# A change to a kernel

A Trainium2 kernel in Tile for eight cores. Each change is traced through the code before it is run; then its result is given, and at the end why.

## The inputs

From the reference program:

~~~python
kernel_name = 'mk_prb_d2_jaxref_r8_9c1601'
~~~

The reference program's inputs, by name, type and shape, before any split over the cores:

~~~text
L0_attn_hidden_states: bfloat16 [2, 1024, 256]
L0_attn_q_w: bfloat16 [256, 256]
L0_attn_q_b: bfloat16 [256]
L0_attn_k_w: bfloat16 [256, 256]
L0_attn_k_b: bfloat16 [256]
L0_attn_v_w: bfloat16 [256, 256]
L0_attn_v_b: bfloat16 [256]
L0_attn_o_w: bfloat16 [256, 256]
L0_attn_o_b: bfloat16 [256]
L0_ffn_W_up: bfloat16 [1024, 256]
L0_ffn_W_gate: bfloat16 [1024, 256]
L0_ffn_W_down: bfloat16 [256, 1024]
L1_attn_q_w: bfloat16 [256, 256]
L1_attn_k_w: bfloat16 [256, 256]
L1_attn_v_w: bfloat16 [256, 256]
L1_attn_q_b: bfloat16 [256]
L1_attn_k_b: bfloat16 [256]
L1_attn_v_b: bfloat16 [256]
L1_attn_out_w: bfloat16 [256, 256]
L1_attn_out_b: bfloat16 [256]
L1_ffn_SU_ug: bfloat16 [256]
L1_ffn_SU_dp: bfloat16 [1024]
L1_ffn_Wscale_ug: bfloat16 [2048]
L1_ffn_Wscale_dp: bfloat16 [256]
L1_ffn_W_up: bfloat16 [1024, 256]
L1_ffn_W_gate: bfloat16 [1024, 256]
L1_ffn_W_down: bfloat16 [256, 1024]
~~~

## The kernel

This version passes the check below. Parts that the changes do not touch are left out, as marked.

~~~python
import ml_dtypes
import numpy as np
from concourse import mybir
import concourse.bass as bass
AF = mybir.ActivationFunctionType
OP = mybir.AluOpType
AX = mybir.AxisListType
BF = mybir.dt.bfloat16
F32 = mybir.dt.float32
ALL = ("core_a", "core_b", "hbm")
GROUPS = [list(range(8))]
def input_shard_spec():
    spec = {"L0_attn_hidden_states": ("core_a", ("core_b", "hbm"), None)}
    for n in ("L0_attn_q_w", "L0_attn_k_w", "L0_attn_v_w", "L0_attn_o_w",
              "L1_attn_q_w", "L1_attn_k_w", "L1_attn_v_w", "L1_attn_out_w",
              "L0_ffn_W_up", "L0_ffn_W_gate",
              "L1_ffn_W_up", "L1_ffn_W_gate", "L1_ffn_W_down"):
        spec[n] = (ALL, None)
    spec["L0_ffn_W_down"] = (None, ALL)
    spec["L1_ffn_Wscale_dp"] = (ALL,)
    return spec
def _hadamard(n):
    h = np.ones((1, 1), np.float32)
    while h.shape[0] < n:
        h = np.block([[h, h], [h, -h]])
    return h.astype(np.float32)
def kernel(tc, ins, outs):
    nc = tc.nc
    V, S, G, PE, SP = nc.vector, nc.scalar, nc.gpsimd, nc.tensor, nc.sync
    out = outs[0]
    of = out[:, :, :].flatten_outer_dims()
    p = np.arange(128)
    h128 = _hadamard(128)
    eye = np.eye(128, dtype=np.float32)
    blk = (p[:, None] // 16 == p[None, :] // 16).astype(np.float32)
    cst_a = nc.inline_tensor(np.concatenate([eye, -eye], 1).astype(ml_dtypes.bfloat16), name="cst_a")
    sel = np.zeros((128, 2, 128), np.float32)
    for jp in range(2):
        for c in range(4):
            for d in range(16):
                sel[16 * (4 * jp + c) + d, jp, 32 * c + d] = 1.0
    cst_b = nc.inline_tensor(np.concatenate([blk, h128, -h128, sel.reshape(128, 256)], 1).astype(ml_dtypes.bfloat16), name="cst_b")
    inv = 1.0 / 10000.0 ** (np.arange(0, 16, 2, dtype=np.float32) / 16)
    ang = np.arange(1024, dtype=np.float32)[None, :] * inv[p % 8][:, None].astype(np.float32)
    sgn = np.where(p % 16 < 8, -1.0, 1.0)[:, None]
    rope = np.zeros((128, 4, 2, 256), np.float32)
    rope[:, :, 0, :] = np.cos(ang).reshape(128, 4, 256)
    rope[:, :, 1, :] = (np.sin(ang) * sgn).reshape(128, 4, 256)
    rope_d = nc.inline_tensor(rope.transpose(1, 0, 2, 3).copy(), name="rope_tab")
    ET = mybir.EngineType
    with tc.sbuf_pool(name="sb", bufs=1) as sb, \
            tc.manual_schedule(engines={ET.PE, ET.Activation, ET.DVE, ET.Pool, ET.SP}):
        def T(shape, dt, name):
            return sb.tile(shape, dt, name=name)
        def mm(o, l, r, first, last=False):
            PE.matmul(o, lhsT=l, rhs=r, start=first, stop=last, skip_group_check=True)
        def fl(ap):
            return ap.rearrange("p a b -> p (a b)")
        LQ, LK, SHIFT = 745.0, 330.0, 45.0
        gshape = {"efl": [128, 8, 6], "ekr": [128, 8, 512], "easum": [128, 8, 3], "e0": [128, 8, 8, 32], "e2u": [128, 8, 256], "e2g": [128, 8, 256],
                  "ekv": [128, 8, 34], "e2b": [128, 8, 256], "e1": [128, 12, 8, 32], "e3a": [128, 8, 512], "ek0": [128, 8, 256],
                  "ev": [128, 8, 512], "ek1": [128, 8, 256], "e3b": [128, 8, 256], "fin0": [128, 8, 256],
                  "fin1": [128, 8, 256], "fin2": [128, 8, 256]}
        gat = {n: T(sh, F32 if n in ("easum", "ekv", "efl") else BF, n) for n, sh in gshape.items()}
        cctx = tc.collective(replica_groups=GROUPS, shared_outs=[t[:] for t in gat.values()], sems=len(gat))
        cc = cctx.__enter__()
        gsem = dict(zip(gat, cc.sems))
        def bcast(n, src, pat="R p f -> S p R f", dst=None):
            dst = gat[n][:] if dst is None else dst
            cc.remote_dma_broadcast_einops(dst, src, remote_sem=gsem[n], repeat=pat)
            cc.wait_inc(gsem[n], 16, acquire=[dst])
        u0 = T([128, 3, 256], BF, "u0")
        SP.dma_start(out=u0[:, 0, :], in_=ins["L0_ffn_W_up"][:, :])
        SP.dma_start(out=u0[:, 1, :], in_=ins["L0_ffn_W_gate"][:, :])
        SP.dma_start(out=u0[:, 2, :].rearrange("p (t e) -> p t e", t=2),
                     in_=ins["L0_ffn_W_down"][:, :].rearrange("(t p) e -> p t e", p=128))
        ca = T([128, 256], BF, "ca")
        SP.dma_start(out=ca[:], in_=cst_a[:, :])
        wn0 = T([128, 256], BF, "wn0")
        x = T([128, 2, 256], BF, "x")
        SP.dma_start(out=x[:], in_=ins["L0_attn_hidden_states"][0, :, :].rearrange("(t p) d -> p t d", p=128))
        for i, n in enumerate(("q", "k", "v", "o")):
            (SP, SP, G, G)[i].dma_start(out=wn0[32 * i:32 * i + 32, :], in_=ins[f"L0_attn_{n}_w"][:, :])
        cbm = T([128, 640], BF, "cbm")
        ident, nident = ca[:, 0:128], ca[:, 128:256]
        mask, had, nhad = cbm[:, 0:128], cbm[:, 128:256], cbm[:, 256:384]
        rowb = T([128, 8, 256], BF, "rowb")
        V.memset(rowb[:], 0.0)
        rows = {}
        for i, n in enumerate(("L0_attn_k_b", "L0_attn_v_b", "L0_attn_q_b", "L0_attn_o_b", "L1_attn_k_b",
                               "L1_attn_v_b", "L1_attn_q_b", "L1_attn_out_b")):
            rows[n] = rowb[:, i, :]
        def row_dma(n):
            SP.dma_start(out=rows[n][0:1, :], in_=ins[n][:].unsqueeze(0))
        for n in ("L0_attn_k_b", "L0_attn_v_b", "L0_attn_q_b"):
            row_dma(n)
        wn1 = T([128, 256], BF, "wn1")
        for i, n in enumerate(("q", "k", "v", "out")):
            SP.dma_start(out=wn1[32 * i:32 * i + 32, :], in_=ins[f"L1_attn_{n}_w"][:, :])
        u1 = T([128, 2, 256], BF, "u1")
        brA = T([12, 128], BF, "brA")
        SP.dma_start(out=cbm[:], in_=cst_b[:, :])
        SP.dma_start(out=brA[2:4, :], in_=ins["L1_ffn_SU_ug"][:].rearrange("(t p) -> t p", t=2))
        SP.dma_start(out=brA[4:12, :], in_=ins["L1_ffn_SU_dp"][:].rearrange("(t p) -> t p", t=8))
        SP.dma_start(out=u1[:, 0, :], in_=ins["L1_ffn_W_up"][:, :])
        SP.dma_start(out=u1[:, 1, :], in_=ins["L1_ffn_W_gate"][:, :])
        for n in ("L0_attn_o_b", "L1_attn_k_b", "L1_attn_q_b", "L1_attn_v_b"):
            row_dma(n)
        pid_sp = SP.partition_id()
        cs = T([128, 2, 256], F32, "cs")
        pos = SP.snap(pid_sp % 4)
        SP.dma_start(out=cs[:].unsqueeze(0).rearrange("a p b c -> p a b c"),
                     in_=rope_d[bass.ds(pos, 1), :, :, :].rearrange("a p b c -> p a b c"))
        d1 = T([32, 1024], BF, "d1")
        SP.dma_start(out=d1[:], in_=ins["L1_ffn_W_down"][:, :])
        dsc = T([32, 1], BF, "dsc")
        SP.dma_start(out=dsc[:], in_=ins["L1_ffn_Wscale_dp"][:].unsqueeze(1))
        row_dma("L1_attn_out_b")
        wrm = T([128, 512], BF, "wrm")
        V.memset(wrm[:], 0.0)
        ones = T([128, 256], BF, "ones")
        V.memset(ones[:], 0.0)
        V.memset(ones[0:1, :], 1.0)
        rsw = T([128, 2, 256], BF, "rsw")
        V.memset(rsw[:], 0.0)
# ... lines 126 to 142 left out
        psa = tc.psum_pool(name="psa", bufs=1)
        pa = psa.__enter__()
        nps = [0]
        def PS(bank, shape, dt, name):
            nps[0] += 1
            return pa.tile(shape, dt, name=name, tag=f"p{nps[0]}", bufs=1, offset=2048 * bank)
        def warm(n, cols=512, bank=7):
            w = PS(bank, [128, 512], F32, "w")
            for _ in range(n):
                mm(w[:, 0:cols], wrm[:, 0:128], wrm[:, 0:cols], True, True)
        asum = T([128, 3], F32, "asum")
        ajunk = T([128, 3, 256], BF, "ajunk")
# ... lines 155 to 159 left out
        def ln_stat(src, tag, t):
            if t == 0:
                ln[tag] = (T([128, 2, 2], F32, f"mv{tag}"), T([128, 2], F32, f"ve{tag}"), T([128, 2], F32, f"rs{tag}"))
            mv, ve, rs = ln[tag]
            st = T([128, 6], F32, f"st{tag}{t}")
            V.bn_stats(out=st[:], in_=src[t])
            V.bn_aggr(out=mv[:, t, :], in_=st[:])
            V.tensor_scalar(ve[:, t:t + 1], mv[:, t, 1:2], 1e-5, None, OP.add)
            G.tensor_tensor(rs[:, t:t + 1], ve[:, t:t + 1], pwr[:, 0:1], OP.pow)
        def ln_apply(src, tag, mid=None):
            mv, _, rs = ln[tag]
            xn = T([128, 2, 256], BF, f"xn{tag}")
            xt = T([128, 2, 256], BF, f"xt{tag}")
            pt = [PS((3, 4)[kt], [128, 2, 128], BF, f"pt{tag}{kt}") for kt in range(2)]
            for t in range(2):
                V.tensor_scalar(xn[:, t, :], src[t], mv[:, t, 0:1], rs[:, t:t + 1], OP.subtract, OP.mult)
                for kt in range(2):
                    PE.transpose(pt[kt][:, t, :], xn[:, t, 128 * kt:128 * kt + 128], ident)
                if t == 0 and mid:
                    mid()
            S.copy(xt[:, 0, :], fl(pt[0][:]))
            V.tensor_copy(xt[:, 1, :], fl(pt[1][:]))
            return xt
        xs = [x[:, t, :] for t in range(2)]
        warm(6)
        pw0 = PS(0, [128, 2, 128], BF, "pw0")
        for kt in range(2):
            PE.transpose(pw0[:, kt, :], wn0[:, 128 * kt:128 * kt + 128], ident)
        wt0 = T([128, 256], BF, "wt0")
        S.copy(wt0[:], fl(pw0[:]))
# ... lines 190 to 193 left out
        ln_stat(xs, "0", 1)
        warm(1)
        pas = PS(1, [128, 24], F32, "pas")
        mm(pas[:], onesf[:], fl(easum[:]), True, True)
        warm(5)
        tsum = T([128, 3], F32, "tsum")
        V.tensor_reduce(tsum[:], pas[:].rearrange("p (r c) -> p c r", c=3), AX.X, OP.add)
        scl = T([128, 3], F32, "scl")
        V.tensor_scalar(scl[:], tsum[:], 1.0 / 262144.0, 1e-8, OP.mult, OP.add)
        thr = T([128, 2, 3], F32, "thr")
        V.tensor_scalar(thr[:, 0, :], scl[:], 0.5, None, OP.mult)
# ... lines 205 to 209 left out
        def quant_a(i, bank):
            V.tensor_scalar(tq[:, i, 0, :], u0[:, i, :], thr[:, 0, i:i + 1], None, OP.is_gt)
            V.tensor_scalar(tq[:, i, 1, :], u0[:, i, :], thr[:, 1, i:i + 1], None, OP.is_lt)
            pw2 = qps[i] = PS(bank, [128, 2, 128], F32, "pw2")
            for h in range(2):
                mm(pw2[:, h, :], tq[:, i, 0, 128 * h:128 * h + 128], ident, h == 0)
                mm(pw2[:, h, :], tq[:, i, 1, 128 * h:128 * h + 128], nident, False, True)
        def quant_b(i):
            S.copy(wt2[:, i, :], fl(qps[i][:]))
            if i < 2:
                bcast(("e2u", "e2g")[i], wt2[:, i, :])
# ... lines 221 to 229 left out
        def ffn0_mm(i, fp, bank):
            pf = PS(bank, [128, 2, 256], F32, "pf")
            for f in range(2):
                for kt in range(2):
                    mm(pf[:, f, :], e2[i][:, 2 * fp + f, kt, :], xt0[:, kt, :], kt == 0 and f == 0, kt == 1)
            return pf
        ups = {}
        def ffn0_up(fp, bank):
            pf = ffn0_mm(0, fp, bank)
            S.activation(th[:, fp, :], fl(pf[:]), AF.Tanh, scale=hs0)
            ups[fp] = pf
        def ffn0_ta(fp):
            V.scalar_tensor_tensor(ta[:, fp, :], th[:, fp, :], 1.0, fl(ups[fp][:]), OP.add, OP.mult)
        def ffn0_gate_a(fp, bank):
            pf = ffn0_mm(1, fp, bank)
            S.activation(gg[:, fp, :], fl(pf[:]), AF.Copy, scale=cprod[:])
        def ffn0_gate_b(fp):
            V.tensor_tensor(fl(h0[:, 2 * fp:2 * fp + 2, :]), ta[:, fp, :], gg[:, fp, :], OP.mult)
# ... lines 248 to 269 left out
        pm = mask.rearrange("p (a b) -> p a b", b=32)
# ... lines 271 to 274 left out
        G.dma_start(out=brA[0:2, :].unsqueeze(1), in_=wsc[:, bass.ds(pid_g, 1), :])
# ... lines 276 to 281 left out
        for kt in range(2):
# ... lines 283 to 302 left out
        e1v = e1[:].rearrange("p (k m) r c -> p k m (r c)", k=2)
# ... lines 304 to 344 left out
        y0 = [PS((6, 7)[t], [128, 256], F32, f"y0{t}") for t in range(2)]
# ... lines 346 to 348 left out
        def ffn0_down(fs, ts=(0, 1)):
            for f in fs:
                for t in ts:
                    mm(y0[t][:], h0[:, f, 128 * t:128 * t + 128], e2b[:, f, :], False, f == 7)
        kvt = T([128, 34], F32, "kvt")
        V.tensor_reduce(kvt[:], ekv[:, bass.ds(b4, 4), :].rearrange("p r f -> p f r"), AX.X, OP.add)
        kbd = T([128, 2, 8, 17], BF, "kbd")
        V.tensor_tensor(kbd[:], mask.rearrange("p (h e) -> p h e", h=8)[:, :, 0].unsqueeze(1).unsqueeze(3).to_broadcast([128, 2, 8, 17]),
# ... lines 357 to 362 left out
        for t in range(2):
            pn.append(PS((1, 4)[t], [128, 16, 17], F32, f"pn{t}"))
            for m in range(2):
                mm(pn[t][:, 8 * m:8 * m + 8, :], qp[:, m, 128 * t:128 * t + 128], kbd[:, m, :, :], m == 0, True)
        ffn0_gate_a(3, 3)
        for t in range(2):
            V.tensor_scalar(rz0[:, t, :], pn[t][:, :, 16], 1e-6, None, OP.add)
        ffn0_gate_b(1)
        for t in range(2):
# ... lines 372 to 377 left out
        for i in range(2):
            for kt in range(2):
                mm(pu1[:, 2 * i + kt, :], u1[:, i, 128 * kt:128 * kt + 128], du[:, i, :], i == 0 and kt == 0, True)
        ut = T([128, 4, 128], BF, "ut")
        S.copy(ut[:], pu1[:])
# ... lines 383 to 393 left out
        for t in range(2):
            ffn0_down(range(6, 8), (t,))
            for m in range(2):
                mm(y0[t][:], at0[:, m, 128 * t:128 * t + 128], e0v[:, m, 3, :], False, m == 1)
        pd1 = PS(5, [128, 8, 32], F32, "pd1")
        for t in range(8):
            mm(pd1[:, t, :], d1[:, 128 * t:128 * t + 128], dd[:], t == 0, True)
        dt_ = T([128, 256], BF, "dt_")
        S.copy(dt_[:], fl(pd1[:]))
        ph1 = PS(2, [128, 2, 2, 128], F32, "ph1")
        for k2 in range(2):
            for kt in range(2):
                mm(ph1[:, :, k2, :], nhad if (k2 == 1 and kt == 1) else had, utv[:, :, kt, :], k2 == 0 and kt == 0, kt == 1)
        wt3 = T([128, 2, 2, 128], BF, "wt3")
        for k2 in range(2):
            S.activation(wt3[:, :, k2, :], ph1[:, :, k2, :], AF.Copy, scale=su_ug[:, k2:k2 + 1])
        e3a = gat["e3a"]
        e3av = e3a[:].rearrange("p r (i k c) -> p r i k c", i=2, k=2)
        ys = [y0[t][:] for t in range(2)]
        ln_stat(ys, "1", 0)
        ln_stat(ys, "1", 1)
# ... lines 415 to 417 left out
        G.memset(vb[:, :, :, 16:17], 1.0)
        warm(2, 512, 0)
        wa = T([128, 256], F32, "wa")
        def down_first():
            warm(1, 512, 0)
            ph2 = PS(0, [128, 256], F32, "ph2")
            mm(ph2[:], had, dt_[:], True, True)
            S.copy(wa[:], ph2[:])
            proj_b(pq0, 0, "L1_attn_q_b", 0)
        x1 = T([128, 2, 256], F32, "x1")
        def half(pp, j):
            return pp[j][:] if isinstance(pp, list) else pp[:, j, :]
        def proj_b(pp, mi, n, m):
            bs = (rows[n], rsw[:, 1 - mi, :])
            for j in range(2):
                mm(half(pp, j), bs[j][:, 128 * m:128 * m + 128], ones[:, :], j == 0 or isinstance(pp, list))
        def proj(pp, mi, m):
            for j, mm_ in enumerate((mi, mi + 4)):
                for kt in range(2):
                    mm(half(pp, j), e1v[:, kt, mm_, 128 * m:128 * m + 128], xt1[:, kt, :], False, kt == 1)
        pk0 = [PS((5, 1)[j], [128, 256], F32, f"pk0{j}") for j in range(2)]
        pq0 = PS(2, [128, 2, 256], F32, "pq0")
        proj_b(pk0, 1, "L1_attn_k_b", 0)
        xt1 = ln_apply(ys, "1", down_first)
        kT = T([128, 2, 256], BF, "kT")
        qT = T([128, 2, 256], BF, "qT")
        ek = [gat["ek0"], gat["ek1"]]
        ev = gat["ev"]
        def rope_a(pp):
            ra = sb.tile([128, 2, 256], F32, name="ra", tag="ra", bufs=2)
            V.tensor_tensor(ra[:], pp[:], cs[:], OP.mult)
            return ra
        def ropes(dst, pp, m):
            ra = sb.tile([128, 2, 256], F32, name="ra", tag="ra", bufs=2)
            if isinstance(pp, list):
                for j in range(2):
                    V.tensor_tensor(ra[:, j, :], pp[j][:], cs[:, j, :], OP.mult)
            else:
                V.tensor_tensor(ra[:], pp[:], cs[:], OP.mult)
            V.tensor_tensor(dst[:, m, :], ra[:, 0, :], ra[:, 1, :], OP.add)
        sq = T([128, 2, 2, 256], BF, "sq")
        kg = T([128, 2, 256], BF, "kg")
        def norms(m, i, bank):
            n2 = PS(bank, [128, 256], F32, "n2")
            mm(n2[:], mask, sq[:, m, i, :], True, True)
            return n2
        def kgate(m, bank):
            n2 = norms(m, 0, bank)
            V.scalar_tensor_tensor(kg[:, m, :], n2[:], LK, kT[:, m, :], OP.is_le, OP.mult)
            return n2
        qm = T([128, 2, 2, 2, 128], BF, "qm")
        plim = T([128, 2], F32, "plim")
        for e in range(2):
            G.tensor_scalar(plim[:, e:e + 1], par[:, e:e + 1], LQ + 1.0, -1.0, OP.mult, OP.add)
        def qsquare(m):
            V.tensor_tensor(sq[:, m, 1, :], qT[:, m, :], qT[:, m, :], OP.mult)
        def qmask(m, n2):
            for e in range(2):
                V.scalar_tensor_tensor(qm[:, m, :, e, :], n2[:].rearrange("p (t c) -> p t c", t=2), plim[:, e:e + 1],
                                       qT[:, m, :].rearrange("p (t c) -> p t c", t=2), OP.is_le, OP.mult)
        proj(pk0, 1, 0)
        ropes(kT, pk0, 0)
        S.activation(sq[:, 0, 0, :], pk0[0][:], AF.Square)
        proj(pq0, 0, 0)
        S.activation(sq[:, 0, 1, :], pq0[:, 0, :], AF.Square)
        kgate(0, 3)
        bcast("ek0", kg[:, 0, :])
        pv = PS(1, [128, 2, 256], F32, "pv")
        for t in range(2):
            mm(pv[:, t, :], ones[:, 0:128], rows["L1_attn_v_b"], t == 0)
            for kt in range(2):
                mm(pv[:, t, :], xt1[:, kt, 128 * t:128 * t + 128], e1v[:, kt, 2, :], False, kt == 1)
        vn = T([128, 2, 256], BF, "vn")
        n2q = norms(0, 1, 4)
        S.copy(vn[:], pv[:])
        for t in range(2):
            S.copy(x1[:, t, :], y0[t][:])
        bcast("ev", fl(vn[:]))
        wt4 = T([128, 8, 32], BF, "wt4")
        def down_second():
            wb = T([128, 256], F32, "wb")
            src, dst = wa, wb
            for g in (1, 2, 4):
                sv = src[:].rearrange("p (a b c) -> p a b c", b=2, c=32 * g)
                dv = dst[:].rearrange("p (a b c) -> p a b c", b=2, c=32 * g)
                G.tensor_tensor(dv[:, :, 0, :], sv[:, :, 0, :], sv[:, :, 1, :], OP.add)
                G.tensor_tensor(dv[:, :, 1, :], sv[:, :, 0, :], sv[:, :, 1, :], OP.subtract)
                src, dst = dst, src
            G.tensor_tensor(wt4[:], src[:].rearrange("p (t c) -> p t c", t=8),
                            su_dp.unsqueeze(2).to_broadcast([128, 8, 32]), OP.mult)
# ... lines 508 to 513 left out
        rk1 = rope_a(pk1)
        h1 = T([128, 8, 256], BF, "h1")
        th1 = T([128, 8, 256], BF, "th1")
        gt1 = T([128, 8, 256], BF, "gt1")
        pgs = {}
        def ffn1_gate(h, bank):
            pf = PS(bank, [128, 2, 256], F32, "pg")
            for f in range(2):
                for kt in range(2):
                    mm(pf[:, f, :], e3av[:, 2 * h + f, 1, kt, :], xt1[:, kt, :], kt == 0 and f == 0, kt == 1)
            S.activation(fl(th1[:, 2 * h:2 * h + 2, :]), fl(pf[:]), AF.Tanh, scale=0.5)
            pgs[h] = pf
        def ffn1_silu(h):
            V.scalar_tensor_tensor(fl(gt1[:, 2 * h:2 * h + 2, :]), fl(th1[:, 2 * h:2 * h + 2, :]), 1.0, fl(pgs[h][:]), OP.add, OP.mult)
        kb = [(T([128, 1, 2, 128], BF, f"kba{m}"), T([128, 3, 2, 128], BF, f"kbb{m}")) for m in range(2)]
        def kcopy(m):
            V.tensor_copy(kb[m][0][:].rearrange("p r t c -> p r (t c)"), ek[m][:, bass.ds(b4, 1), :])
            V.tensor_copy(kb[m][1][:].rearrange("p r t c -> p r (t c)"), ek[m][:, bass.ds(b41, 3), :])
        def vcopy():
            for t in range(2):
                V.tensor_copy(vb[:].rearrange("p (r t) h c -> p r t h c", t=2)[:, :, t, :, 0:16],
                              ev[:, bass.ds(b4, 4), 256 * t:256 * t + 256].rearrange("p r (h c) -> p r h c", h=16))
        for g in (1, 2, 3, 0):
            ffn1_gate(g, 4 + g)
        kcopy(0)
        for g in (1, 2, 3, 0):
            ffn1_silu(g)
        y1 = None
        pus = [None] * 4
        def ffn1_up(f):
            h = f // 2
            if f % 2 == 0:
                pus[h] = PS(7, [128, 2, 256], F32, "pu")
            for kt in range(2):
                mm(pus[h][:, f % 2, :], e3av[:, f, 0, kt, :], xt1[:, kt, :], kt == 0 and f % 2 == 0, kt == 1)
            if f % 2 == 1:
                V.tensor_tensor(h1[:, 2 * h:2 * h + 2, :], gt1[:, 2 * h:2 * h + 2, :], pus[h][:], OP.mult)
        e3b = gat["e3b"]
        e3bv = e3b[:].rearrange("p r (t c) -> p r t c", t=8)
        def ffn1_down(i):
            nonlocal y1
            if i == 0:
                y1 = PS(6, [128, 2, 256], F32, "y1")
                for t in range(2):
                    mm(y1[:, t, :], ones[:, 0:128], rows["L1_attn_out_b"], t == 0)
                return
            f = i - 1
            for t in range(2):
                mm(y1[:, t, :], h1[:, f, 128 * t:128 * t + 128], e3bv[:, :, f, :], False)
        pq1 = [None]
        def q1(j):
            if j == 0:
                pq1[0] = PS(5, [128, 2, 256], F32, "pq1")
            bs = (rows["L1_attn_q_b"], rsw[:, 1, :])
            mm(pq1[0][:, j, :], bs[j][:, 128:256], ones[:, :], j == 0)
            for kt in range(2):
                mm(pq1[0][:, j, :], e1v[:, kt, 4 * j, 128:256], xt1[:, kt, :], False, kt == 1)
            if j == 1:
                ropes(qT, pq1[0], 1)
                qsquare(1)
        gat_e = gat["efl"]
        flg = T([128, 1], mybir.dt.int32, "flg")
        safe = T([128, 1], F32, "safe")
        mx = T([128, 6], F32, "mx")
        fmx = T([128, 4], F32, "fmx")
        limt = T([128, 2, 2], F32, "limt")
        G.memset(limt[:, :, 0], LK)
        G.memset(limt[:, :, 1], LQ)
        bad = T([128, 5], BF, "bad")
        G.memset(bad[:], 0.0)
        kbar = T([128, 2], F32, "kbar")
        kbm = T([128, 2, 8], BF, "kbm")
        mn = T([8, 1], F32, "mn")
        cnt = T([128, 1], F32, "cnt")
        ats = T([128, 2, 256], BF, "ats")
        G.memset(ats[:], 0.0)
        all1 = T([128, 128], BF, "all1")
        G.memset(all1[:], 1.0)
        hm = T([128, 8], F32, "hm")
        G.tensor_copy(hm[:], mask.rearrange("p (h e) -> p h e", h=8)[:, :, 0])
        def peak():
            n2 = PS(6, [128, 2, 256], F32, "n2p")
            mm(fl(n2[:]), mask, fl(sq[:, 0, :, :]), True, True)
            V.tensor_reduce(mx[:, 0:2], n2[:], AX.X, OP.max)
        def spread():
            V.tensor_reduce(mx[:, 4:6], kT[:], AX.X, OP.add)
            bcast("efl", mx[:])
            bcast("ekr", fl(kT[:]))
        def flags_a():
            V.tensor_reduce(fmx[:], gat_e[:, :, 0:4].rearrange("p r c -> p c r"), AX.X, OP.max)
            V.tensor_tensor(bad[:, 0:4], fmx[:], fl(limt[:]), OP.is_gt)
            V.tensor_reduce(kbar[:], gat_e[:, bass.ds(b4, 4), 4:6].rearrange("p r c -> p c r"), AX.X, OP.add)
            V.tensor_tensor(kbm[:], hm[:].unsqueeze(1).to_broadcast([128, 2, 8]),
                            kbar[:].unsqueeze(2).to_broadcast([128, 2, 8]), OP.mult)
        def flags_b():
            pm = PS(6, [8, 2, 256], F32, "pm")
            for m in range(2):
                mm(pm[:, m, :], kbm[:, m, :], qT[:, m, :], m == 0, True)
            V.tensor_reduce(mn[:], fl(pm[:]), AX.X, OP.min)
            V.tensor_scalar(bad[0:8, 4:5], mn[:], (SHIFT - 79.0) * 4.0 * 1024.0, None, OP.is_lt)
        def flags_c():
            pb = PS(7, [128, 5], F32, "pb")
            mm(pb[:], all1[:], bad[:], True, True)
            V.tensor_reduce(cnt[:], pb[:], AX.X, OP.add)
            V.tensor_scalar(safe[:], cnt[:], 0.5, None, OP.is_lt)
            V.tensor_scalar(flg[:], cnt[:], 0.5, None, OP.is_gt)
        reg = None
        def exact_flag():
            nonlocal reg
            reg = nc.values_load(flg[0:1, 0:1], min_val=0, max_val=1,
                                 skip_runtime_bounds_check_because="a flag, 0 or 1")
        def exact():
            with tc.If(reg > 0):
                kbu = T([128, 2, 1024], BF, "kbu")
                ekr = gat["ekr"][:].rearrange("p r (m c) -> p r m c", m=2)
                for m in range(2):
                    V.tensor_copy(kbu[:, m, :].rearrange("p (r c) -> p r c", r=4), ekr[:, bass.ds(b4, 4), m, :])
                oall = T([128, 32, 16], BF, "oall")
                with tc.For_i(0, 32) as i:
                    exact_head(kbu, oall, i)
                pt = PS(7, [128, 2, 256], BF, "ptx")
                for b in range(4):
                    PE.transpose(pt[:, b // 2, 128 * (b % 2):128 * (b % 2) + 128], fl(oall[:, 8 * b:8 * b + 8, :]), ident)
                V.tensor_copy(ats[:], pt[:])
        def exact_head(kbu, oall, i):
            h, mt, m = i % 8, i // 8, i // 16
            qh = sb.tile([128, 128], BF, name="qh", tag="qh")
            V.tensor_scalar(qh[:], fl(qT[:])[:, bass.ds(mt * 128, 128)], hm[:, bass.ds(h, 1)], None, OP.mult)
            ps = PS(0, [128, 1024], F32, "sx")
            for j in range(2):
                mm(ps[:, 512 * j:512 * j + 512], qh[:], kbu[:, bass.ds(m, 1), 512 * j:512 * j + 512].rearrange("p a c -> p (a c)"), True, True)
            nm = sb.tile([128, 2], F32, name="nm", tag="nm")
            V.tensor_reduce(nm[:, 0:1], ps[:], AX.X, OP.max)
            V.tensor_scalar(nm[:, 1:2], nm[:, 0:1], -0.25, None, OP.mult)
            px = sb.tile([128, 1024], BF, name="px", tag="px")
            S.activation(px[:], ps[:], AF.Exp, scale=0.25, bias=nm[:, 1:2])
            pt = PS(2, [128, 8, 128], BF, "ptp")
            for b in range(8):
                PE.transpose(pt[:, b, :], px[:, 128 * b:128 * b + 128], ident)
            pts = sb.tile([128, 8, 128], BF, name="pts", tag="pts")
            V.tensor_copy(pts[:], pt[:])
            o = PS(3, [128, 32], F32, "ox")
            for b in range(8):
                mm(o[:], pts[:, b, :], vb[:, b, bass.ds(h + m * 8, 1), :].rearrange("p a c -> p (a c)"), b == 0, b == 7)
            rz = sb.tile([128, 1], F32, name="rzx", tag="rzx")
            V.reciprocal(rz[:], o[:, 16:17])
            V.tensor_scalar(oall[:, bass.ds(i, 1), :], o[:, 0:16].unsqueeze(1), rz[:], None, OP.mult)
        tiles = ((0, 128), (128, 64), (192, 64))
        chunks = [(ti, m, jp, kc) for ti in range(3) for m in range(2) for jp in range(2) for kc in range((4, 2, 2)[ti])]
        prs = [None] * 32
        po, ost = {}, {}
        onek = T([128, 32], BF, "onek")
        G.memset(onek[:], 1.0)
        wop = T([128, 4, 256], BF, "wop")
        selv = cbm[:, 384:640].rearrange("p (j c) -> p j c", j=2)
        def scores(ci):
            ti, m, jp, kc = chunks[ci]
            q0, qw = tiles[ti]
            nk = 256 // qw
            s = PS(2 * (ci % 2), [128, 2, nk, 2 * qw], F32, "s")
            for kk in range(nk):
                b = kc * nk + kk
                for j in range(2):
                    r0 = 32 * (2 * jp + j)
                    mm(s[:, j, kk, :], kb[m][min(b // 2, 1)][r0:r0 + 32, max(b // 2 - 1, 0), b % 2, :],
                       qm[r0:r0 + 32, m, q0 // 128, :, q0 % 128:q0 % 128 + qw], kk == 0, True)
            prs[ci] = sb.tile([128, 2, nk, 2, qw], BF, name="pr", tag="pr", bufs=7)
            S.activation(prs[ci][:].rearrange("p a b c d -> p (a b c d)"),
                         s[:].rearrange("p a b c -> p (a b c)"), AF.Exp, scale=0.25, bias=-SHIFT)
        def values(ci):
            ti, m, jp, kc = chunks[ci]
            qw = tiles[ti][1]
            nk = 256 // qw
            if ti < 2:
                if jp == 0 and kc == 0:
                    po[ti, m] = PS(4 + m, [128, 2, qw], F32, "po")
                o, z = po[ti, m][:, jp, :], None
            else:
                if kc == 0 and (m == 1 or jp == 0):
                    po[ti, m, jp] = PS((4, 4, 5, 7)[2 * m + jp], [128, 2, 2 - m, qw], F32, "po2")
                t = po[ti, m, 0 if m == 0 else jp]
                o, z = t[:, 0, jp * (1 - m), :], t[:, 1, jp * (1 - m), :]
            fresh = ti < 2 and kc == 0 and jp == 0
            if ti == 2 and kc == 0 and (jp == 0 or m == 1):
                n = 2 * (2 - m) * qw
                mm(t[:].rearrange("p a b c -> p (a b c)"), ones[:, 0:128], tiny[:, 0:n], True)
            for kk in range(nk):
                b = kc * nk + kk
                last = b == 7
                for j in range(2):
                    for e in range(2):
                        c = 2 * j + e
                        mm(o[32 * c:32 * c + 32, :], vb[:, b, 8 * m + 4 * jp + c, :], prs[ci][:, j, kk, e, :],
                           fresh and kk == 0, last)
                if z is not None:
                    for j in range(2):
                        for e in range(2):
                            c = 2 * j + e
                            mm(z[32 * c:32 * c + 32, :], onek[:], prs[ci][:, j, kk, e, :], False, last)
        def norm_a(ti, m):
            o = T([128, 2, tiles[ti][1]], BF, f"oT{ti}{m}")
            V.tensor_copy(o[:], po[ti, m][:])
            ost[ti, m] = o
        def norm_b(ti, m):
            qw = tiles[ti][1]
            pt = PS(4 + m, [qw, 2, 4, 32], BF, "pto")
            for g in range(2):
                PE.transpose(pt[:, g, :, :].rearrange("p a b -> p (a b)"), ost[ti, m][:, g, :], ident)
            rz = T([qw, 2, 4], F32, f"rz{ti}{m}")
            V.tensor_scalar(rz[:], pt[:, :, :, 16], 1e-36, None, OP.max)
            V.reciprocal(rz[:], rz[:])
            on = T([qw, 2, 4, 16], BF, f"on{ti}{m}")
            V.scalar_tensor_tensor(on[:], pt[:, :, :, 0:16], safe[0:qw, :], rz[:].unsqueeze(3).to_broadcast([qw, 2, 4, 16]),
                                   OP.mult, OP.mult)
            ost[ti, m] = on
        def norm_c(ti, m):
            qw = tiles[ti][1]
            pt = PS(4 + m, [128, qw], BF, "ptc")
            PE.transpose(pt[:], ost[ti, m][:].rearrange("p a b c -> p (a b c)"), ident[0:qw, 0:qw])
            ot = T([128, qw], BF, f"ot{ti}{m}")
            V.tensor_tensor(ot[:], pt[:], ats[:, m, tiles[ti][0]:tiles[ti][0] + qw], OP.add)
            ost[ti, m] = ot
        def yrows(ti):
            q0, qw = tiles[ti]
            return slice(q0 % 128, q0 % 128 + qw), q0 // 128
        def mm_exact(ti, m):
            r, t = yrows(ti)
            q0, qw = tiles[ti]
            mm(y1[r, t, :], ats[:, m, q0:q0 + qw], e1v[:, m, 3, :], False)
        def norm_d(ti, m):
            r, t = yrows(ti)
            mm(y1[r, t, :], ost[ti, m][:], e1v[:, m, 3, :], False, m == 1)
        def norm_z(m, jps):
            t = po[2, m, 0 if m == 0 else jps[0]]
            n = len(jps)
            rz = T([128, n, 64], F32, f"rzz{m}{jps[0]}")
            V.reciprocal(rz[:], t[:, 1, :, :])
            at = T([128, n, 64], BF, f"at{m}{jps[0]}")
            V.scalar_tensor_tensor(at[:], t[:, 0, :, :], safe[:], rz[:], OP.mult, OP.mult)
            ost[2, m, jps[0]] = at
        def norm_y(m, jps):
            r, t = yrows(2)
            for i, jp in enumerate(jps):
                mm(y1[r, t, :], ost[2, m, jps[0]][:, i, :], wop[:, 2 * m + jp, :], False, m == 1 and jp == 1)
        def out_weights(m):
            pw = PS(7, [128, 2, 256], F32, "pwo")
            for jp in range(2):
                mm(pw[:, jp, :], selv[:, jp, :], e1v[:, m, 3, :], jp == 0, True)
            V.tensor_copy(wop[:, 2 * m:2 * m + 2, :], pw[:])
        def store(ti):
            r, t = yrows(ti)
            qw = tiles[ti][1]
            res = T([128, 256], BF, f"res{ti}")
            V.tensor_tensor(res[r, :], y1[r, t, :], x1[r, t, :], OP.add)
            f = gat[f"fin{ti}"]
            bcast(f"fin{ti}", res[r, :], dst=f[r, :, :])
            SP.dma_start(out=of.rearrange("(r t p) d -> t p r d", t=256 // qw, p=qw)[tiles[ti][0] // qw], in_=f[r, :, :])
        side = {i: [] for i in range(34)}
        def kadd():
            V.tensor_tensor(kT[:, 1, :], rk1[:, 0, :], rk1[:, 1, :], OP.add)
            V.tensor_tensor(sq[:, 1, 0, :], kT[:, 1, :], kT[:, 1, :], OP.mult)
        side[1].append(kadd)
        n2k = []
        def k1():
            n2k.append(kgate(1, 6))
            bcast("ek1", kg[:, 1, :])
            bcast("e3b", fl(wt4[:]))
        def q1m():
            n2 = norms(1, 1, 5)
            qmask(1, n2)
            V.tensor_reduce(mx[:, 2:3], n2k[0][:], AX.X, OP.max)
            kcopy(1)
            n2k.append(n2)
        side[1].append(lambda: q1(0))
        side[3].append(k1)
        side[5].append(q1m)
        side[2].append(lambda: q1(1))
        for f in range(8):
            side[(7, 9, 11, 15)[f // 2]].append(lambda f=f: ffn1_up(f))
        for i in range(9):
            side[(17, 19, 19, 21, 21, 23, 23, 25, 25)[i]].append(lambda i=i: ffn1_down(i))
        for c0, ti, m in ((10, 0, 0), (18, 0, 1), (22, 1, 0), (26, 1, 1)):
            for d, fn in ((0, norm_a), (6 if c0 == 10 else 1, norm_b), (7 if c0 == 10 else 3 - ti, norm_c)):
                side[c0 + d].append(lambda fn=fn, ti=ti, m=m: fn(ti, m))
        side[7].append(peak)
        side[8].append(lambda: V.tensor_reduce(mx[:, 3:4], n2k[1][:], AX.X, OP.max))
        side[8].append(spread)
        side[12].append(flags_a)
        side[13].append(flags_b)
        side[15].insert(0, flags_c)
        side[23].append(lambda: out_weights(0))
        side[27] += [lambda: mm_exact(2, 0), lambda: mm_exact(2, 1)]
        side[27].append(lambda: out_weights(1))
        side[16].append(exact_flag)
        side[17].insert(0, exact)
        side[25] += [lambda: norm_d(0, 0), lambda: norm_d(0, 1), lambda: store(0)]
        side[29] += [lambda: norm_d(1, 0), lambda: norm_d(1, 1), lambda: store(1)]
        side[30].append(lambda: norm_z(0, (0, 1)))
        done = 0
        for ci in range(32):
            scores(ci)
            if ci == 1:
                vcopy()
            if (ci % 2 == 0 and ci >= 4) or ci == 31:
                while done < (31 if ci == 31 else ci - 1):
                    values(done)
                    if done == 29:
                        norm_z(1, (0,))
                    done += 1
            if ci in (5, 14, 15, 16, 17, 19, 21, 25):
                warm(1, 512 if 15 <= ci <= 21 else 256, 6 if ci < 15 and ci != 5 else 7)
            elif ci in (0, 2, 3):
                warm((2, 0, 1, 1)[ci], 384, (3, 6, 6, 6)[ci])
            for fn in side[ci]:
                fn()
        values(31)
        norm_y(0, (0, 1))
        norm_y(1, (0,))
        norm_z(1, (1,))
        norm_y(1, (1,))
        store(2)
        psa.__exit__(None, None, None)
        cctx.__exit__(None, None, None)
~~~

## The check

Each version is built for the chip and then run in the instruction-level simulator with its race detector on. The run must end, and the outputs must be finite and agree with the reference within bounds. A version can fail by a data race, a semaphore race, a deadlock, NaN or inf, wrong values, a read of memory that it has not written, or a refusal by the build. The simulator fills memory that was never written with NaN and refuses most reads of bytes that still belong to an earlier tile. Tile gives a tile its slot at its first write; tiles of one tag take their slots in the order in which the code first writes them, while other ready work may be reordered; a deadlock over slots is found when the kernel is built.

## Change 1, to the kernel above

~~~diff
--- before.py
+++ after.py
@@ -34,12 +34,7 @@
     eye = np.eye(128, dtype=np.float32)
     blk = (p[:, None] // 16 == p[None, :] // 16).astype(np.float32)
     cst_a = nc.inline_tensor(np.concatenate([eye, -eye], 1).astype(ml_dtypes.bfloat16), name="cst_a")
-    sel = np.zeros((128, 2, 128), np.float32)
-    for jp in range(2):
-        for c in range(4):
-            for d in range(16):
-                sel[16 * (4 * jp + c) + d, jp, 32 * c + d] = 1.0
-    cst_b = nc.inline_tensor(np.concatenate([blk, h128, -h128, sel.reshape(128, 256)], 1).astype(ml_dtypes.bfloat16), name="cst_b")
+    cst_b = nc.inline_tensor(np.concatenate([blk, h128, -h128], 1).astype(ml_dtypes.bfloat16), name="cst_b")
     inv = 1.0 / 10000.0 ** (np.arange(0, 16, 2, dtype=np.float32) / 16)
     ang = np.arange(1024, dtype=np.float32)[None, :] * inv[p % 8][:, None].astype(np.float32)
     sgn = np.where(p % 16 < 8, -1.0, 1.0)[:, None]
@@ -81,7 +76,7 @@
         SP.dma_start(out=x[:], in_=ins["L0_attn_hidden_states"][0, :, :].rearrange("(t p) d -> p t d", p=128))
         for i, n in enumerate(("q", "k", "v", "o")):
             (SP, SP, G, G)[i].dma_start(out=wn0[32 * i:32 * i + 32, :], in_=ins[f"L0_attn_{n}_w"][:, :])
-        cbm = T([128, 640], BF, "cbm")
+        cbm = T([128, 384], BF, "cbm")
         ident, nident = ca[:, 0:128], ca[:, 128:256]
         mask, had, nhad = cbm[:, 0:128], cbm[:, 128:256], cbm[:, 256:384]
         rowb = T([128, 8, 256], BF, "rowb")
@@ -475,6 +470,8 @@
             for e in range(2):
                 V.scalar_tensor_tensor(qm[:, m, :, e, :], n2[:].rearrange("p (t c) -> p t c", t=2), plim[:, e:e + 1],
                                        qT[:, m, :].rearrange("p (t c) -> p t c", t=2), OP.is_le, OP.mult)
+        for t in range(2):
+            mm(y0[t][:], ones[:, 0:128], rows["L1_attn_out_b"], False)
         proj(pk0, 1, 0)
         ropes(kT, pk0, 0)
         S.activation(sq[:, 0, 0, :], pk0[0][:], AF.Square)
@@ -540,13 +537,13 @@
             ffn1_silu(g)
         y1 = None
         pus = [None] * 4
-        def ffn1_up(f):
+        def ffn1_up(u):
+            f, kt = u // 2, u % 2
             h = f // 2
-            if f % 2 == 0:
-                pus[h] = PS(7, [128, 2, 256], F32, "pu")
-            for kt in range(2):
-                mm(pus[h][:, f % 2, :], e3av[:, f, 0, kt, :], xt1[:, kt, :], kt == 0 and f % 2 == 0, kt == 1)
-            if f % 2 == 1:
+            if u % 4 == 0:
+                pus[h] = PS((7, 6)[h % 2], [128, 2, 256], F32, "pu")
+            mm(pus[h][:, f % 2, :], e3av[:, f, 0, kt, :], xt1[:, kt, :], u % 4 == 0, kt == 1)
+            if u % 4 == 3:
                 V.tensor_tensor(h1[:, 2 * h:2 * h + 2, :], gt1[:, 2 * h:2 * h + 2, :], pus[h][:], OP.mult)
         e3b = gat["e3b"]
         e3bv = e3b[:].rearrange("p r (t c) -> p r t c", t=8)
@@ -554,12 +551,8 @@
             nonlocal y1
             if i == 0:
                 y1 = PS(6, [128, 2, 256], F32, "y1")
-                for t in range(2):
-                    mm(y1[:, t, :], ones[:, 0:128], rows["L1_attn_out_b"], t == 0)
-                return
-            f = i - 1
-            for t in range(2):
-                mm(y1[:, t, :], h1[:, f, 128 * t:128 * t + 128], e3bv[:, :, f, :], False)
+            t, f = i // 8, i % 8
+            mm(y1[:, t, :], h1[:, f, 128 * t:128 * t + 128], e3bv[:, :, f, :], i == 0)
         pq1 = [None]
         def q1(j):
             if j == 0:
@@ -585,8 +578,13 @@
         kbm = T([128, 2, 8], BF, "kbm")
         mn = T([8, 1], F32, "mn")
         cnt = T([128, 1], F32, "cnt")
-        ats = T([128, 2, 256], BF, "ats")
-        G.memset(ats[:], 0.0)
+        wop = T([128, 4, 256], BF, "wop")
+        G.memset(wop[:], 0.0)
+        wopv = wop[:].rearrange("p (m j) e -> p m j e", m=2)
+        for jp in range(2):
+            for c in range(4):
+                h16 = 16 * (4 * jp + c)
+                SP.dma_start(out=wopv[32 * c:32 * c + 16, :, jp, :], in_=e1v[h16:h16 + 16, :, 3, :])
         all1 = T([128, 128], BF, "all1")
         G.memset(all1[:], 1.0)
         hm = T([128, 8], F32, "hm")
@@ -594,7 +592,7 @@
         def peak():
             n2 = PS(6, [128, 2, 256], F32, "n2p")
             mm(fl(n2[:]), mask, fl(sq[:, 0, :, :]), True, True)
-            V.tensor_reduce(mx[:, 0:2], n2[:], AX.X, OP.max)
+            n2k.append(n2)
         def spread():
             V.tensor_reduce(mx[:, 4:6], kT[:], AX.X, OP.add)
             bcast("efl", mx[:])
@@ -606,13 +604,13 @@
             V.tensor_tensor(kbm[:], hm[:].unsqueeze(1).to_broadcast([128, 2, 8]),
                             kbar[:].unsqueeze(2).to_broadcast([128, 2, 8]), OP.mult)
         def flags_b():
-            pm = PS(6, [8, 2, 256], F32, "pm")
+            pm = PS(4, [8, 2, 256], F32, "pm")
             for m in range(2):
                 mm(pm[:, m, :], kbm[:, m, :], qT[:, m, :], m == 0, True)
             V.tensor_reduce(mn[:], fl(pm[:]), AX.X, OP.min)
             V.tensor_scalar(bad[0:8, 4:5], mn[:], (SHIFT - 79.0) * 4.0 * 1024.0, None, OP.is_lt)
         def flags_c():
-            pb = PS(7, [128, 5], F32, "pb")
+            pb = PS(4, [128, 5], F32, "pb")
             mm(pb[:], all1[:], bad[:], True, True)
             V.tensor_reduce(cnt[:], pb[:], AX.X, OP.add)
             V.tensor_scalar(safe[:], cnt[:], 0.5, None, OP.is_lt)
@@ -634,7 +632,11 @@
                 pt = PS(7, [128, 2, 256], BF, "ptx")
                 for b in range(4):
                     PE.transpose(pt[:, b // 2, 128 * (b % 2):128 * (b % 2) + 128], fl(oall[:, 8 * b:8 * b + 8, :]), ident)
+                ats = T([128, 2, 256], BF, "ats")
                 V.tensor_copy(ats[:], pt[:])
+                for t in range(2):
+                    for m in range(2):
+                        mm(y1[:, t, :], ats[:, m, 128 * t:128 * t + 128], e1v[:, m, 3, :], False)
         def exact_head(kbu, oall, i):
             h, mt, m = i % 8, i // 8, i // 16
             qh = sb.tile([128, 128], BF, name="qh", tag="qh")
@@ -664,8 +666,6 @@
         po, ost = {}, {}
         onek = T([128, 32], BF, "onek")
         G.memset(onek[:], 1.0)
-        wop = T([128, 4, 256], BF, "wop")
-        selv = cbm[:, 384:640].rearrange("p (j c) -> p j c", j=2)
         def scores(ci):
             ti, m, jp, kc = chunks[ci]
             q0, qw = tiles[ti]
@@ -731,15 +731,11 @@
             pt = PS(4 + m, [128, qw], BF, "ptc")
             PE.transpose(pt[:], ost[ti, m][:].rearrange("p a b c -> p (a b c)"), ident[0:qw, 0:qw])
             ot = T([128, qw], BF, f"ot{ti}{m}")
-            V.tensor_tensor(ot[:], pt[:], ats[:, m, tiles[ti][0]:tiles[ti][0] + qw], OP.add)
+            V.tensor_copy(ot[:], pt[:])
             ost[ti, m] = ot
         def yrows(ti):
             q0, qw = tiles[ti]
             return slice(q0 % 128, q0 % 128 + qw), q0 // 128
-        def mm_exact(ti, m):
-            r, t = yrows(ti)
-            q0, qw = tiles[ti]
-            mm(y1[r, t, :], ats[:, m, q0:q0 + qw], e1v[:, m, 3, :], False)
         def norm_d(ti, m):
             r, t = yrows(ti)
             mm(y1[r, t, :], ost[ti, m][:], e1v[:, m, 3, :], False, m == 1)
@@ -755,11 +751,6 @@
             r, t = yrows(2)
             for i, jp in enumerate(jps):
                 mm(y1[r, t, :], ost[2, m, jps[0]][:, i, :], wop[:, 2 * m + jp, :], False, m == 1 and jp == 1)
-        def out_weights(m):
-            pw = PS(7, [128, 2, 256], F32, "pwo")
-            for jp in range(2):
-                mm(pw[:, jp, :], selv[:, jp, :], e1v[:, m, 3, :], jp == 0, True)
-            V.tensor_copy(wop[:, 2 * m:2 * m + 2, :], pw[:])
         def store(ti):
             r, t = yrows(ti)
             qw = tiles[ti][1]
@@ -775,37 +766,34 @@
         side[1].append(kadd)
         n2k = []
         def k1():
-            n2k.append(kgate(1, 6))
+            n2k.append(kgate(1, 7))
             bcast("ek1", kg[:, 1, :])
             bcast("e3b", fl(wt4[:]))
         def q1m():
             n2 = norms(1, 1, 5)
             qmask(1, n2)
-            V.tensor_reduce(mx[:, 2:3], n2k[0][:], AX.X, OP.max)
+            V.tensor_reduce(mx[:, 2:3], n2k[1][:], AX.X, OP.max)
             kcopy(1)
-            n2k.append(n2)
+            V.tensor_reduce(mx[:, 0:2], n2k[0][:], AX.X, OP.max)
+            V.tensor_reduce(mx[:, 3:4], n2[:], AX.X, OP.max)
+            spread()
         side[1].append(lambda: q1(0))
         side[3].append(k1)
         side[5].append(q1m)
         side[2].append(lambda: q1(1))
-        for f in range(8):
-            side[(7, 9, 11, 15)[f // 2]].append(lambda f=f: ffn1_up(f))
-        for i in range(9):
-            side[(17, 19, 19, 21, 21, 23, 23, 25, 25)[i]].append(lambda i=i: ffn1_down(i))
+        for u in range(16):
+            side[(7, 7, 7, 9, 9, 9, 11, 11, 11, 13, 13, 15, 15, 15, 17, 17)[u]].append(lambda u=u: ffn1_up(u))
+        for i in range(16):
+            side[(19, 19, 19, 21, 21, 21, 23, 23, 23, 25, 25, 27, 27, 27, 29, 29)[i]].append(lambda i=i: ffn1_down(i))
         for c0, ti, m in ((10, 0, 0), (18, 0, 1), (22, 1, 0), (26, 1, 1)):
             for d, fn in ((0, norm_a), (6 if c0 == 10 else 1, norm_b), (7 if c0 == 10 else 3 - ti, norm_c)):
                 side[c0 + d].append(lambda fn=fn, ti=ti, m=m: fn(ti, m))
-        side[7].append(peak)
-        side[8].append(lambda: V.tensor_reduce(mx[:, 3:4], n2k[1][:], AX.X, OP.max))
-        side[8].append(spread)
-        side[12].append(flags_a)
-        side[13].append(flags_b)
+        side[3].insert(0, peak)
+        side[11].append(flags_a)
+        side[13].insert(0, flags_b)
         side[15].insert(0, flags_c)
-        side[23].append(lambda: out_weights(0))
-        side[27] += [lambda: mm_exact(2, 0), lambda: mm_exact(2, 1)]
-        side[27].append(lambda: out_weights(1))
         side[16].append(exact_flag)
-        side[17].insert(0, exact)
+        side[21].insert(0, exact)
         side[25] += [lambda: norm_d(0, 0), lambda: norm_d(0, 1), lambda: store(0)]
         side[29] += [lambda: norm_d(1, 0), lambda: norm_d(1, 1), lambda: store(1)]
         side[30].append(lambda: norm_z(0, (0, 1)))
@@ -820,10 +808,8 @@
                     if done == 29:
                         norm_z(1, (0,))
                     done += 1
-            if ci in (5, 14, 15, 16, 17, 19, 21, 25):
-                warm(1, 512 if 15 <= ci <= 21 else 256, 6 if ci < 15 and ci != 5 else 7)
-            elif ci in (0, 2, 3):
-                warm((2, 0, 1, 1)[ci], 384, (3, 6, 6, 6)[ci])
+            if ci in (0, 2, 5):
+                warm((2, 0, 1, 1, 1, 1)[ci], (384, 384, 384, 0, 0, 256)[ci], (3, 6, 6, 6, 6, 6)[ci])
             for fn in side[ci]:
                 fn()
         values(31)
~~~

### Trace

1. The hunks in order.
 - `sel` leaves `cst_b`; `cbm` shrinks from 640 to 384 columns.
 - Two bias matmuls now add `L1_attn_out_b` to `y0[t]` (banks 6, 7).
 - `ffn1_up` becomes 16 units, with `pu` alternating banks 7 and 6.
 - `ffn1_down` becomes 16 units into `y1` (bank 6).
 - `wop` is zeroed by GpSimd and filled by 8 SP DMAs from `e1v`.
 - `peak` (bank 6) appends its tile to `n2k` and no longer reduces it.
 - `pm` and `pb` move to bank 4.
 - `exact` owns `ats` and adds into `y1`.
 - `norm_c` becomes a copy; `mm_exact` and `out_weights` go.
 - `kgate(1, ...)` moves to bank 7; `q1m` does all three reduces and `spread`.
 - The side schedule moves, and warm calls stay only at ci 0, 2 and 5.

2. Constants. `cst_b` is now 128+128+128 = 384 columns, equal to `cbm`. `mask`, `had` and `nhad` end at 384. `selv` is gone with its only reader, `out_weights`. Closed.

3. Bias into `y0`. Does it corrupt the second layer norm? `ln_stat(ys, ...)` and `ln_apply(ys, ...)` are traced earlier, so their reads precede this write in dependency order. `ones[:, 0:128]` has only row 0 at 1, so each output row gains the bias row once. The flag is False and earlier matmuls on `y0` set the bits, so it adds. `S.copy(x1[:, t, :], y0[t][:])` comes later, and `store` adds `x1`. The bias is counted once, since the former bias matmuls into `y1` are removed. Closed.

4. `ffn1_up`. u=0: f=0, kt=0, bank 7, start True. u=2: f=1, kt=0, start False on columns whose bits the first start cleared, so it overwrites. u=3: kt=1, then the multiply into `h1[:, 0:2]`. u=4 opens bank 6, u=8 bank 7, u=12 bank 6. u=15 runs at side 17. Each `pu` is read before the next one in its bank opens. Closed.

5. `ffn1_down`. i=0 at side 19 is t=0, f=0, start True, which clears the whole 2 KiB bank's bits on all quadrants (the Trainium skill, PSUM page). i=8 at side 23 is t=1, f=0, start False: with clear bits it overwrites. i=7 ends t=0 at side 23, before `store(0)` at side 25. i=15 at side 29 precedes `norm_d(1, 0)`, because the loop appended it first. `h1` is complete at side 17. Closed.

6. `exact` at side 21 runs after `y1` was opened at 19. It may write `y1[:, 1, :]` before i=8. Taken: it overwrites there and sets the bits, so i=8 adds. Not taken: i=8 overwrites. Both give the right sum. `ats` is written and read only inside the branch. `ptx` in bank 7 follows the `pu` of h=2, which is read at side 13. Closed.

7. `wop`. For jp=1, c=3: source rows 112..127, destination rows 96..111, `wopv[..., :, 1, :]`, shape [16, 2, 256] on both sides, both bf16. Index 2*m+jp matches `norm_y`. `G.memset(wop[:], 0.0)` writes the remaining rows first, and the DMAs overlap it as tracked writes. Partitions come from dim 0 alone. Closed.

8. `pm` and `pb` in bank 4. `po[0, 0]` is there until `norm_a` at side 10, when values 0..8 have been issued and its last chunk, 7, is among them. `flags_b` is at 13, `flags_c` at 15, and `norm_b(0, 0)` reopens bank 4 at 16. Closed.

9. `n2k` indices. `side[3].insert(0, peak)` puts `peak` ahead of `k1`. So `n2k[0]` is the [128, 2, 256] tile in bank 6 and `n2k[1]` is the `kgate` tile in bank 7. The reduces `mx[:, 0:2]` from `n2k[0]` and `mx[:, 2:3]` from `n2k[1]` fit. `sq[:, 0]` is complete before ci 0. Indexing closes; lifetimes remain. `n2k[0]` lives from side 3 to `q1m` at side 5, where it used to be reduced at once.

10. Does anything open bank 6 between side 3 and `q1m`? At ci=3 and 4 there is no warm now. At ci=5 the loop runs `scores(5)`, then `if ci in (0, 2, 5): warm(...)`, then `side[5]`. Index 5 of the tuples gives count 1, columns 256, bank `(3, 6, 6, 6, 6, 6)[5]` = 6. So `PS(6, [128, 512], F32, "w")` takes all 2048 bytes at offset 12288, exactly those of `n2p`, and its matmul is traced before the reduce of `n2k[0]`. The earlier line chose `6 if ci < 15 and ci != 5 else 7`, giving bank 7 at ci=5, when the tile held over to `q1m` was the one in bank 6.

11. Is there an order in which both work? `w` has its own tag but a fixed `offset`, so its first write needs `n2p` released, and the release depends on all accessors of `n2p`, including `V.tensor_reduce(mx[:, 0:2], n2k[0][:], AX.X, OP.max)`. Under `tc.manual_schedule` with PE and DVE named, each keeps its written order.
 - PE: warm matmul in bank 6, then `mm(n2[:], mask, sq[:, m, i, :], True, True)` of `norms(1, 1, 5)`.
 - DVE: `qmask(1, n2)`, which reads that second result, the reduce of `n2k[1]`, `kcopy(1)`, then the reduce of `n2k[0]`.
 The warm matmul waits for the last reduce. The reduce stands behind `qmask`. `qmask` waits for the norms matmul. That matmul stands behind the warm matmul. The cycle is closed and depends on no timing.

12. Could it show otherwise? If the fixed offset let `w` take the bytes without waiting for a later-traced reader, the reduce would read a tile whose bytes had passed to `w`, and it would be refused or return zeros. The slot rule, with releases after every accessor, points to the wait instead.

13. Remaining places. Bank 7 at side 5 holds the `kgate` tile, and the next user, `pu` at side 7, comes after its reduce. `flags_a` at 11 follows `spread` at 5. `ot` without `ats` is right, because `exact` adds its part to `y1` directly and `safe` zeroes the fast part. No second fault appears.

14. Weighing. The arithmetic of the regrouped matmuls, `wop` and `exact` closes. The one fault is the ci=5 warm in bank 6 while the peak tile still awaits its reader behind an instruction that needs the PE past that warm. It is met on every schedule, and the build's slot allocation should find it. The forecast is a deadlock; a refused or stale read is the lesser alternative.

Verdict before the run: it deadlocks (chance of passing: 5 in 100).

### Result

The version deadlocked.

~~~text
concourse.bass_interp.DeadlockException: Deadlock detected!
Tile w_788 (needed by I-789, InstMatmult from kernel.py::51) is waiting for a slot of tag 'p66' of pool 'psa' (bufs=1); live tiles on the bytes of that tag's free slots: n2p_740.
If tiles on the same bytes must be live at the same time, give one of them other bytes, for example with offset= or a larger ring window.
Core 0, ins I-791, InstMatmult from kernel.py::51 deadlocked waiting for instruction I-789, InstMatmult from kernel.py::51 to start in instruction I-791
Core 0, ins I-792, InstTensorScalarPtr from kernel.py::471 deadlocked waiting for instruction I-791, InstMatmult from kernel.py::51 to complete in instruction I-792
Core 0, ins I-793, InstTensorScalarPtr from kernel.py::471 deadlocked waiting for instruction I-791, InstMatmult from kernel.py::51 to complete in instruction I-793
Core 0, ins I-793, InstTensorScalarPtr from kernel.py::471 deadlocked waiting for instruction I-792, InstTensorScalarPtr from kernel.py::471 to start in instruction I-793
Core 0, ins I-794, InstTensorReduce from kernel.py::775 deadlocked waiting for instruction I-793, InstTensorScalarPtr from kernel.py::471 to start in instruction I-794
Core 0, ins I-795, InstTensorCopy from kernel.py::527 deadlocked waiting for instruction I-794, InstTensorReduce from kernel.py::775 to start in instruction I-795
Core 0, ins I-796, InstTensorCopy from kernel.py::528 deadlocked waiting for instruction I-795, InstTensorCopy from kernel.py::527 to start in instruction I-796
Core 0, ins I-797, InstTensorReduce from kernel.py::777 deadlocked waiting for instruction I-796, InstTensorCopy from kernel.py::528 to start in instruction I-797
Core 0, ins I-798, InstTensorReduce from kernel.py::778 deadlocked waiting for instruction I-791, InstMatmult from kernel.py::51 to complete in instruction I-798
Core 0, ins I-798, InstTensorReduce from kernel.py::778 deadlocked waiting for 
~~~

## Trying a fix

Steps 10 and 11 found this: `w_788` (I-789) waits for `n2p_740`, whose reader I-797 stands behind I-792, which needs I-791. The message is cut. Bank 7 would repeat the cycle with the `kgate` tile; bank 5, whose `pq1` is already read, is free.

~~~diff
--- before.py
+++ after.py
@@ -810,5 +810,5 @@
                     done += 1
             if ci in (0, 2, 5):
-                warm((2, 0, 1, 1, 1, 1)[ci], (384, 384, 384, 0, 0, 256)[ci], (3, 6, 6, 6, 6, 6)[ci])
+                warm((2, 0, 1, 1, 1, 1)[ci], (384, 384, 384, 0, 0, 256)[ci], (3, 6, 6, 6, 6, 5)[ci])
             for fn in side[ci]:
                 fn()
~~~

At ci=5 `w` now waits only for `pq1`, whose reads in `ropes` are traced at side 2, and for its bank `norms(1, 1, 5)` then waits only for the warm matmul ahead of it on the PE. `po[0, 1]` opens bank 5 at ci=10. No space is added. The risk is a second fault hidden so far, in the moved flags, the `wop` DMAs or `exact`; the printed lifetimes close, so a pass is likelier. Chance of passing: 82 in 100.

The patched version passed the check.

The run confirms that moving the ci=5 warm tile to bank 5 cures the fault for the check, and that no further fault there stops the version; it was not run on a chip. No hunk is taken back, and the wait for `pq1` that `w` now has is one that `norms(1, 1, 5)` in bank 5 already needed. The moved flags, the `wop` DMAs and `exact` passed only together, so none is proven alone.

## Why change 1 failed

The rule is the message's own: tiles on the same bytes cannot be live together, so a tile that opens a bank waits for the last access, read or write, of the tile before it. Under `tc.manual_schedule` each listed engine keeps its written order. In the earlier kernel `peak` ran only at `side[7]` and reduced its tile at once, and the warm call at ci=5 took bank 7, clear of the `kgate(1, 6)` tile held for `q1m`.

On a chip. The build stops while the instructions are being ordered, so no program exists and nothing reaches a chip.

The trace in hindsight. The forecast was right, and steps 10 and 11 decided it. Step 10 is right about the earlier kernel too: the tile held over to `q1m` in bank 6 was then that of `kgate(1, 6)`. The words "used to be reduced at once" in step 9 are about `n2p`, which was then made at `side[7]`. Step 6 is false in one number: the `pu` of h=2 is read by the multiply of u=11, which the schedule puts at side 15, not 13. That is still before `exact` at side 21, so its conclusion stands. The result settles step 12's doubt in favour of a wait. Step 12 is too wide in "return zeros": the ci=5 warm call writes only columns 0 to 255, so without a wait only `n2p[:, 0, :]` would be overwritten with zeros. The conclusions of steps 3 to 8 are borne out only by the pass of the patched version, which tests them together. Nothing printed shows whether that run took the branch in `exact`, so the taken case of step 6 rests on the code alone.

To carry over. When a change delays the last use of a tile whose bytes later tiles share, such as a PSUM tile at a fixed bank, under a manual schedule, list every tile opened on those bytes before that use, warm-up matmuls included. Then check whether that use waits, directly or through other instructions, for anything that stands at or behind the later tile's first write on its engine.
